# A change to a kernel

A Trainium2 kernel in raw Bass. Each change is traced through the code before it is run; then its result is given, and at the end why.

## The inputs

From the reference program:

~~~python
kernel_name = 'mk_vit_tower_d1_tok_img4096_r4_6351e1'
~~~

The reference program's inputs, by name, type and shape:

~~~text
x: float32 [32, 128, 64, 2]
L0_tok_log_dt: float32 [128]
L0_tok_B: float32 [128, 64, 2]
L0_tok_inv_A_real: float32 [128, 64]
L0_tok_A_imag: float32 [128, 64]
L0_attn_weight: float32 [1024, 1024]
L0_attn_bias: float32 [1024]
L0_ffn_W: float32 [1024, 1024]
L0_ffn_b: float32 [1024]
L0_ffn_A: float32 [4, 8, 1024]
L0_ffn_Bm: float32 [4, 1024, 8]
L0_ffn_Wr: float32 [4, 1024]
~~~

## The kernel

This version passes the check below. Parts that the changes do not touch are left out, as marked.

~~~python
from contextlib import ExitStack
from math import factorial, log, pi
import concourse.bass as bass
from concourse import mybir
F32 = mybir.dt.float32
F32R = mybir.dt.float32r
F16 = mybir.dt.float16
BF16 = mybir.dt.bfloat16
U32 = mybir.dt.uint32
ALU = mybir.AluOpType
ACT = mybir.ActivationFunctionType
AX = mybir.AxisListType
P = 128
C, H, N = 32, 128, 64
L = 1024
E, R = 4, 8
ER = E * R
G = ER + E
KB = L // P
HT = 8
TT = HT * C
TILES = H // HT
SUB = TT // P
HS = P // C
KL = 3 * ER + 2
HALF = L // 2
# ... lines 27 to 35 left out
LN2 = log(2)
LN2_HI = 0.693359375
LN2_LO = LN2 - LN2_HI
EXPS = 14
# ... lines 40 to 45 stand in the diff
PRE = EXPS + 40
def at_least(engine, semaphore, value):
    if isinstance(value, int) and value <= 0:
        return
    engine.wait_ge(semaphore, value)
def program(nc, x, log_dt, B, inv_A_real, A_imag, attn_w, attn_b, ffn_w, ffn_b, lora_a, lora_b,
            gate_w, out):
    with ExitStack() as ctx:
        def sb(name, shape, dt=F32):
            return ctx.enter_context(nc.sbuf_tensor(name, shape, dt))
        def sem(name):
            return ctx.enter_context(nc.semaphore(name))
        wa_hi = sb("wa_hi", [P, KB, L], F16)
        wa_lo = sb("wa_lo", [P, KB, L], F16)
        wf_hi = sb("wf_hi", [P, KB, L], F16)
        wf_lo = sb("wf_lo", [P, KB, L], F16)
        wg = sb("wg", [P, KB, 2, G], F16)
        lb = sb("lb", [KL, L], F32R)
        ident = sb("ident", [P, P])
# ... lines 65 to 79 left out
        scale = sb("scale", [P, 2])
# ... lines 81 to 92 left out
        h2_tok = sb("h2_tok", [P, SUB, L])
        xn = sb("xn", [P, L])
        x2 = sb("x2", [P, SUB, L])
# ... lines 96 to 102 left out
        lora_split = sb("lora_split", [P, KL], F32R)
        lora_t = sb("lora_t", [KL, P], F32R)
        params = sb("params", [P, 1280])
        spare = sb("spare", [P, L])
        stage = sb("stage", [P, KB, L])
# ... lines 108 to 114 stand in the diff
            return x1[:, :].bitcast(F16).rearrange("p (s k t) -> p s k t", s=2, k=KB)[:, part, :, :]
        def x2_part(i, part):
            return x2[:, i, :].bitcast(F16).rearrange("p (s k t) -> p s k t", s=2, k=KB)[:, part, :, :]
        ps_g1 = ctx.enter_context(nc.psum_tensor("ps_g1", [P, 2, HALF], F32))
        ps_g2 = ctx.enter_context(nc.psum_tensor("ps_g2", [P, 2, HALF], F32))
        ps_a = ctx.enter_context(nc.psum_tensor("ps_a", [P, 2, HALF], F32))
        ps_x = ctx.enter_context(nc.psum_tensor("ps_x", [P, HALF], F32))
        ps_p = ctx.enter_context(nc.psum_tensor("ps_p", [P, HALF], F32))
        def whole(ps):
            return ps[:, :, :].rearrange("p a b -> p (a b)")
# ... lines 125 to 134 left out
        s_wload = [sem(f"weight_block_loaded_{n}") for n in range(2 * KB)]
        s_wg = sem("lora_a_loaded")
        s_wgn = sem("lora_a_loaded_for_norm")
        s_norm = sem("weight_squares_summed")
# ... lines 139 to 145 stand in the diff
        s_wg_t = sem("lora_a_transposed")
        s_wg_hi = sem("lora_a_hi_done")
        s_wg_lo = sem("lora_a_lo_done")
        s_lb = sem("lora_b_loaded")
        s_lbn = sem("lora_b_split")
        s_lbt = sem("lora_b_transposed")
        s_lb_sb = sem("lora_b_copied")
        s_x = sem("x_loaded")
        s_xt = sem("x_transposed")
# ... lines 155 to 159 left out
        s_frac = sem("turn_fractions_ready")
# ... lines 161 to 165 left out
        s_m = sem("m_ready")
# ... lines 167 to 173 left out
        s_xn1, s_xn2 = sem("normalised1_ready"), sem("normalised2_ready")
        s_hi1, s_hi2 = sem("x1_hi_ready"), sem("x2_hi_ready")
        s_lo1, s_lo2 = sem("x1_lo_ready"), sem("x2_lo_ready")
        s_x1, s_x2 = sem("x1_transposed"), sem("x2_transposed")
        s_g1 = sem("attn_product_done")
        s_h2 = sem("h2_ready")
# ... lines 180 to 191 left out
        attn_rows = attn_w.rearrange("(j p) i -> j p i", p=P)
        ffn_rows = ffn_w.rearrange("(j p) i -> j p i", p=P)
        attn_slots = [h2_tok[:, 0, :], h2_tok[:, 1, :], xn[:, :], x2[:, 0, :], x2[:, 1, :], result[:, 0, :],
                      result[:, 1, :], spare[:, :]]
# ... lines 196 to 210 stand in the diff
                "m_im": m_im[:, :, :].rearrange("p a b -> p (a b)")}
        used = dict.fromkeys(area, 0)
        def scratch(where, *shape):
# ... lines 214 to 244 left out
        lbn = params[:, KB * ER:KB * (ER + KL)].bitcast(F32R).rearrange("p (a b) -> p a b", b=KL)
# ... lines 246 to 254 left out
        def _(sp):
            for dst, src in ((ldt, log_dt.rearrange("(h a) -> h a", a=1)), (ia, inv_A_real), (ai, A_imag),
                             (bb, B)):
                sp.dma_start(dst, src).then_inc(s_small, 16)
            def load_x(T):
                at_least(sp, s_xt, T)
# ... lines 261 to 266 stand in the diff
                sp.dma_start_transpose(x1_part(0), by_token(x1_tok[:, :], 0)).then_inc(s_x1, 16)
                sp.wait_ge(s_lo1, 2 * t + i + 1)
                sp.dma_start_transpose(x1_part(1), by_token(x1_tok[:, :], 1)).then_inc(s_x1, 16)
            def turn_x2(t, i):
                at_least(sp, s_g2, 2 * t + i - 1)
                sp.wait_ge(s_hi2, 2 * t + i + 1)
                sp.dma_start_transpose(x2_part(i, 0), by_token(x2_tok, 0)).then_inc(s_x2, 16)
                sp.wait_ge(s_lo2, 2 * t + i + 1)
                sp.dma_start_transpose(x2_part(i, 1), by_token(x2_tok, 1)).then_inc(s_x2, 16)
            def store(t, i):
                sp.wait_ge(s_result, 2 * t + i + 1)
                for q in range(HS):
                    sp.dma_start(out_rows[HT * t + HS * i + q, :, :], result[q * C:(q + 1) * C, i, :])\
                        .then_inc(s_out[i], 16)
            def load_lora_a(rows, landed):
                sp.dma_start(rows[0:ER, :], lora_a.rearrange("e r i -> (e r) i")).then_inc(landed, 16)
                sp.dma_start(rows[ER:G, :], gate_w).then_inc(landed, 16)
            for n in range(KB):
                sp.dma_start(raw_block(n), attn_rows[n]).then_inc(s_wload[n], 16)
            load_x(0)
            sp.dma_start(bias_bc[:, :], attn_b.unsqueeze(0).broadcast_to((P, L))).then_inc(s_bias, 16)
            for n in range(KB, 2 * KB):
                sp.dma_start(raw_block(n), ffn_rows[n - KB]).then_inc(s_wload[n], 16)
            sp.wait_ge(s_pre_dve, PRE)
            load_lora_a(wg_norm_rows, s_wgn)
            sp.wait_ge(s_pre_pe, 2)
            for j in range(KB):
                sp.dma_start(lbm[:, j, :].rearrange("p (e r) -> p e r", e=E),
                             lora_b[:, j * P:(j + 1) * P, :].rearrange("e p r -> p e r")).then_inc(s_lb, 16)
            sp.dma_start(lbb, ffn_b.rearrange("(j p) -> p j", p=P),
                         allow_slow_non_contiguous=True).then_inc(s_lb, 16)
# ... lines 298 to 306 stand in the diff
            turn_x2(0, 1)
            for t in range(1, TILES):
                for i in range(SUB):
# ... lines 310 to 317 left out
            for o in range(2):
                sp.wait_ge(s_result_last, o + 1)
                for q in range(HS if o == 0 else 2):
                    sp.dma_start(out_rows[HT * t + HS + q, :, o * HALF:(o + 1) * HALF],
                                 result[q * C:(q + 1) * C, 1, o * HALF:(o + 1) * HALF]).then_inc(s_out[1], 16)
            sp.wait_ge(s_out[0], 64 * TILES)
            sp.wait_ge(s_out[1], 64 * (TILES - 1) + 128)
        @block.tensor
        def _(pe):
            def turn_x(T):
                pe.wait_ge(s_x, 64 * T + 64)
                at_least(pe, s_xt_sb, T)
                for part in range(2):
                    for i in range(SUB):
                        rows = x_raw[:, i, :, :].rearrange("p d (n r) -> p r (d n)", r=2)[:, part, :]
                        mm = pe.transpose(ps_x[:, part * TT + i * P:part * TT + (i + 1) * P], rows,
                                          ident[:, :])
                mm.then_inc(s_xt, 1)
            def s4(T, i):
                if isinstance(T, int) and (T, i) == (0, 0):
                    pe.wait_ge(s_u_0, 1)
                else:
                    pe.wait_ge(s_u, T + 1)
                pe.wait_ge(s_m, 2 * T + i + 1)
                at_least(pe, s_xn1, 2 * T + i)
                for a in range(KB):
                    for q in range(HS):
                        mm = pe.matmul(ps_a[q * C:(q + 1) * C, a // 4, (a % 4) * P:(a % 4 + 1) * P],
                                       m[:, i, q, a * C:(a + 1) * C], u[:, HS * i + q, :], start=True, stop=True)
                mm.then_inc(s_s4, 1)
            def attn_part(t, i, ks, halves=(0, 1)):
                for k in ks:
                    for part, ws in ((0, wa_hi), (0, wa_lo), (1, wa_hi)):
                        for o in halves:
                            mm = pe.matmul(ps_g1[:, o, :], x1_part(part)[:, k, :], ws[:, k, o * HALF:(o + 1) * HALF],
                                           start=k == 0 and part == 0 and ws is wa_hi,
                                           stop=k == KB - 1 and part == 1)
                return mm
            def attn(t, i):
                pe.wait_ge(s_x1, 32 * (2 * t + i + 1))
                at_least(pe, s_h2, 2 * t + i)
                attn_part(t, i, range(KB)).then_inc(s_g1, 1)
            def add_squares(rows, ps_low, ps_high, first, last):
                for k in range(KB):
                    part = rows[:, k * P:(k + 1) * P]
                    mm = pe.matmul((ps_low, ps_high)[k // 4][:, k % 4 * P:(k % 4 + 1) * P], part, part,
                                   start=first and k % 4 == 0, stop=last and k % 4 == 3)
                return mm
            def square_attn(first, end):
                for n in range(first, end):
                    pe.wait_ge(s_wload[n], 16)
                    mm = add_squares(raw_block(n), ps_g2[:, 0, :], ps_g2[:, 1, :], n == 0, n == KB - 1)
                if end == KB:
                    mm.then_inc(s_norm, 1)
            def square_ffn(first, end):
                for n in range(first, end):
                    pe.wait_ge(s_wload[n], 16)
                    add_squares(raw_block(n), ps_x, ps_p, n == KB, False)
            def square_lora_a():
# ... lines 377 to 383 stand in the diff
                mm.then_inc(s_wt, 1)
            def project(t, i):
                pe.wait_ge(s_x2, 32 * (2 * t + i + 1))
                at_least(pe, s_lora_sb, 2 * t + i)
                x2_hi, x2_lo = x2_part(i, 0), x2_part(i, 1)
                for k in range(KB):
                    pe.matmul(ps_p[:, 0:2 * G], x2_hi[:, k, :], wg[:, k, :, :].rearrange("p a b -> p (a b)"),
                              start=k == 0, stop=False)
                    mm = pe.matmul(ps_p[:, 0:G], x2_lo[:, k, :], wg_hi[:, k, :], start=False, stop=k == KB - 1)
                mm.then_inc(s_proj, 1)
            def ffn_part(t, i, ks):
                if 0 in ks:
                    at_least(pe, s_result, 2 * t + i)
                x2_hi, x2_lo = x2_part(i, 0), x2_part(i, 1)
                for k in ks:
                    for xs, ws in ((x2_hi, wf_hi), (x2_hi, wf_lo), (x2_lo, wf_hi)):
                        for o in range(2):
                            pe.matmul(ps_g2[:, o, :], xs[:, k, :], ws[:, k, o * HALF:(o + 1) * HALF],
                                      start=k == 0 and xs is x2_hi and ws is wf_hi, stop=False)
            def turn_lora(t, i):
                pe.wait_ge(s_soft, 6 * (2 * t + i) + 6)
                pe.transpose(ps_p[0:KL, P:2 * P], lora_split[:, :].bitcast(F32), ident[:, :])\
                    .then_inc(s_lora_t, 1)
            def ffn_end(t, i):
                pe.wait_ge(s_lora_sb, 2 * t + i + 1)
                for o in range(2):
                    mm = pe.matmul(ps_g2[:, o, :], lora_t[:, :], lb[:, o * HALF:(o + 1) * HALF],
                                   start=False, stop=True)
                mm.then_inc(s_g2, 1)
# ... lines 413 to 425 stand in the diff
            pe.wait_ge(s_const, 3)
            pe.wait_ge(s_pre_dve, EXPS + 1)
            pe.transpose(ps_p[:, 0:P], zr.rearrange("p a b -> p (a b)"), ident[:, :]).then_inc(s_pre_pe, 1)
            pe.wait_ge(s_pre_dve, EXPS + 8)
            pe.transpose(ps_a[:, 0, 0:P], zt.rearrange("p a b -> p (a b)"), ident[:, :]).then_inc(s_pre_pe, 1)
            square_attn(2, KB)
            turn_x(0)
            pe.wait_ge(s_pre_act, 6)
            for first, dst, ready in ((0, ps_g1, PRE - 1), (N, ps_a, PRE)):
                pe.wait_ge(s_pre_dve, ready)
                for a in range(KB):
                    mm = pe.transpose(dst[:, a // 4, (a % 4) * P:(a % 4 + 1) * P], qn[:, a, first:first + 2 * N],
                                      ident[:, :])
                mm.then_inc(s_pre_pe, 1)
            pe.wait_ge(s_q, 1)
            turn_weight(0)
            pe.wait_ge(s_xt_sb, 1)
            pe.wait_ge(s_pre_act, 3)
            square_ffn(KB, KB + 2)
            pe.wait_ge(s_diag, 1)
# ... lines 446 to 507 stand in the diff
            def step(t, i):
                b = before(t, i)
                s4(*after(t, i))
                attn(t, i)
                project(*b)
                ffn_part(*b, range(0, 6))
                turn_lora(*b)
                ffn_part(*b, range(6, KB))
                ffn_end(*b)
            with pe.Fori(1, TILES - 1) as t:
                turn_x(t + 1)
# ... lines 519 to 529 left out
            pe.wait_ge(s_h2, 2 * TILES)
            for o in range(2):
# ... lines 532 to 539 left out
                pe.matmul(ps_g1[:, o, :], lora_t[:, :], lb[:, cols], start=False, stop=True).then_inc(s_g2_last, 1)
        @block.scalar
        def _(act):
            def copy_x(T):
                act.wait_ge(s_xt, T + 1)
                at_least(act, s_terms, 4 * T)
                act.activation(x_t[:, :, :].rearrange("p a b -> p (a b)"), ps_x[:, :], ACT.Copy)\
                    .then_inc(s_xt_sb, 1)
            def phases(T):
                for k in range(HT):
                    a = act.activation(phase[:, k, :], steps_b[:, :], ACT.Identity,
                                       scale=z_turn[:, T * HT + k:T * HT + k + 1], bias=quarter[:, :])
                a.then_inc(s_quarter, 1)
# ... lines 553 to 556 left out
            def second_decays():
                act.wait_ge(s_u, 1)
                for k in range(HT):
                    a = act.activation(decay[:, k, :], steps_b[:, :], ACT.Exp, scale=z_re[:, HT + k:HT + k + 1])
                a.then_inc(s_decay, 1)
# ... lines 562 to 568 left out
            def sines(T):
                act.wait_ge(s_frac, T + 1)
                act.activation(turn[:, :, :], turn[:, :, :], ACT.Sin, scale=-BELOW_TWO_PI).then_inc(s_sin, 1)
                act.preload_act_table_set("natural_log_exp_and_others")
# ... lines 573 to 580 left out
            def rstd_guess(T, i, stat, ready, log, done):
                act.wait_ge(ready, 2 * T + i + 1)
                act.activation(stat[:, 3:4], stat[:, 2:3], ACT.Ln, bias=eps[:, :], scale=1 / L).then_inc(log, 1)
                act.wait_ge(log, 2 * T + i + 1)
                act.activation(stat[:, 4:5], stat[:, 3:4], ACT.Exp, scale=-0.5).then_inc(done, 1)
            def high_1(T, i):
                act.wait_ge(s_xn1, 2 * T + i + 1)
                at_least(act, s_x1, 32 * (2 * T + i))
                act.activation(by_token(x1_tok[:, :], 0), y[:, :], ACT.Copy).then_inc(s_hi1, 1)
            def high_2(t, i):
                act.wait_ge(s_xn2, 2 * t + i + 1)
                at_least(act, s_x2, 32 * (2 * t + i))
                act.activation(by_token(x2_tok, 0), xn[:, :], ACT.Copy).then_inc(s_hi2, 1)
            def gate_exp(t, i):
# ... lines 595 to 608 stand in the diff
            act.wait_ge(s_pre_dve, EXPS + 1)
            act.activation(th, zr[:, 0, :], ACT.Tanh, scale=0.5).then_inc(s_pre_act, 1)
            act.activation(ex, zr[:, 0, :], ACT.Exp).then_inc(s_pre_act, 1)
            act.wait_ge(s_pre_pe, 1)
            act.activation(z_re[:, :], ps_p[:, 0:P], ACT.Copy).then_inc(s_pre_act, 1)
# ... lines 614 to 622 left out
            act.activation(cs, ph_k, ACT.Sin, bias=half_pi[:, :], scale=-BELOW_TWO_PI).then_inc(s_pre_act, 1)
            act.wait_ge(s_pre_pe, 2)
            act.activation(z_turn[:, :], ps_a[:, 0, 0:P], ACT.Copy).then_inc(s_pre_act, 1)
            act.wait_ge(s_pre_act, 6)
            phases(0)
            copy_x(0)
            act.wait_ge(s_bias, 16)
            act.activation(bias_bc[:, :], bias_bc[:, :], ACT.Copy, accum_out=bias_stat[:, 0:1])\
                .then_inc(s_bias_act, 1)
            act.wait_ge(s_pre_pe, 3)
            act.activation(q1[:, :, :].rearrange("p a b -> p (a b)"), whole(ps_g1), ACT.Copy).then_inc(s_q, 1)
            act.wait_ge(s_pre_pe, 4)
            act.activation(q2[:, :, :].rearrange("p a b -> p (a b)"), whole(ps_a), ACT.Copy).then_inc(s_q, 1)
            sines(0)
            first_decays(1)
# ... lines 638 to 677 stand in the diff
            def step(t, i, waves):
                n = after(t, i)
                square_1(*n)
                rstd_guess(*n, stat_1, s_ssq1, s_log1, s_y1)
# ... lines 682 to 685 left out
                if waves:
                    sines(t + 1)
# ... lines 688 to 707 left out
        def _(pool):
            pool.memset(ident[:, :], 0.0).then_inc(s_wall, 1)
# ... lines 710 to 720 left out
            def waves(T):
                pool.wait_ge(s_frac, T)
# ... lines 723 to 735 left out
        def _(dve):
# ... lines 737 to 818 left out
            def round_turns(T):
                dve.wait_ge(s_quarter, T + 1)
                dve.tensor_scalar(turn[:, :, :], phase[:, :, :], MAGIC, MAGIC, ALU.add, ALU.subtract)\
                    .then_inc(s_round, 1)
                dve.wait_ge(s_round, T + 1)
                dve.tensor_tensor(turn[:, :, :], turn[:, :, :], phase[:, :, :], ALU.subtract).then_inc(s_frac, 1)
            def make_u(T):
                dve.wait_ge(s_sin, T + 1)
                dve.wait_ge(s_decay, T + 1)
                at_least(dve, s_s4, 2 * T)
# ... lines 829 to 833 left out
                dve.tensor_tensor(u[:, heads, :], decay[:, heads, :], turn[:, heads, :], ALU.mult)\
                    .then_inc((s_u_0, s_u)[half], 1)
            def make_m(T, i):
# ... lines 837 to 842 stand in the diff
                    f = (q1, q2)[part][:, :, columns(T, i)].rearrange("p a h -> p h a")\
                        .unsqueeze(3).broadcast_to((P, HS, KB, C))
                    if isinstance(T, int) and J == 0:
                        dve.wait_ge(s_q, part + 1)
                    dve.tensor_tensor(dst.rearrange("p h (a c) -> p h a c", a=KB), c, f, ALU.mult)\
                        .then_inc(s_terms, 1)
                dve.wait_ge(s_terms, 2 * J + 2)
                dve.tensor_tensor(m[:, i, :, :], m[:, i, :, :], m_im[:, :, :], ALU.add).then_inc(s_m, 1)
            def keep_h(T, i):
                J = 2 * T + i
                dve.wait_ge(s_s4, J + 1)
                dve.scalar_tensor_tensor(out=h_tok[:, i, :], in0=whole(ps_a), scalar=1.0, in1=bias_bc[:, :],
                                         op0=ALU.mult, op1=ALU.add, accum_out=stat_1[:, 0:1]).then_inc(s_htok, 1)
                dve.wait_ge(s_htok, J + 1)
                dve.tensor_scalar(stat_1[:, 1:2], stat_1[:, 0:1], -1 / L, bias_stat[:, 3:4], ALU.mult, ALU.add)\
                    .then_inc(s_nm1, 1)
            def newton(J, stat, guess, step_done):
                dve.wait_ge(guess, J + 1)
                dve.tensor_scalar(stat[:, 5:6], stat[:, 2:3], 1 / L, EPS, ALU.mult, ALU.add).then_inc(step_done, 1)
                dve.wait_ge(step_done, 4 * J + 1)
                dve.tensor_scalar(stat[:, 6:7], stat[:, 4:5], stat[:, 4:5], stat[:, 5:6], ALU.mult, ALU.mult)\
                    .then_inc(step_done, 1)
                dve.wait_ge(step_done, 4 * J + 2)
                dve.tensor_scalar(stat[:, 6:7], stat[:, 6:7], -0.5 * XSCALE, 1.5 * XSCALE, ALU.mult, ALU.add)\
                    .then_inc(step_done, 1)
                dve.wait_ge(step_done, 4 * J + 3)
                dve.tensor_scalar(stat[:, 7:8], stat[:, 6:7], stat[:, 4:5], None, ALU.mult).then_inc(step_done, 1)
                dve.wait_ge(step_done, 4 * J + 4)
            def normalise_1(T, i):
                J = 2 * T + i
                newton(J, stat_1, s_y1, s_nw1)
                at_least(dve, s_lo1, J)
                dve.tensor_scalar(y[:, :], whole(ps_a), stat_1[:, 1:2], stat_1[:, 7:8],
                                  ALU.add, ALU.mult).then_inc(s_xn1, 1)
            def low_1(T, i):
                dve.wait_ge(s_hi1, 2 * T + i + 1)
                at_least(dve, s_x1, 32 * (2 * T + i))
                dve.tensor_tensor(by_token(x1_tok[:, :], 1), y[:, :], by_token(x1_tok[:, :], 0), ALU.subtract)\
                    .then_inc(s_lo1, 1)
            def keep_h2(t, i):
                j = 2 * t + i
                dve.wait_ge(s_g1, j + 1)
                at_least(dve, s_result, j - 1)
                dve.scalar_tensor_tensor(out=h2_tok[:, i, :], in0=whole(ps_g1), scalar=unscale[:, 0:1],
                                         in1=h_tok[:, i, :], op0=ALU.mult, op1=ALU.add,
                                         accum_out=stat_2[:, 0:1]).then_inc(s_h2, 1)
                dve.wait_ge(s_h2, j + 1)
                dve.tensor_scalar(stat_2[:, 1:2], stat_2[:, 0:1], -1 / L, None, ALU.mult).then_inc(s_nm2, 1)
            def normalise_2(t, i):
                j = 2 * t + i
                newton(j, stat_2, s_y2, s_nw2)
                at_least(dve, s_lo2, j)
                dve.tensor_scalar(xn[:, :], h2_tok[:, i, :], stat_2[:, 1:2], stat_2[:, 7:8], ALU.add, ALU.mult)\
                    .then_inc(s_xn2, 1)
            def low_2(t, i):
                dve.wait_ge(s_hi2, 2 * t + i + 1)
                at_least(dve, s_x2, 32 * (2 * t + i))
                dve.tensor_tensor(by_token(x2_tok, 1), xn[:, :], by_token(x2_tok, 0), ALU.subtract)\
                    .then_inc(s_lo2, 1)
            def gate_begin(t, i):
                k = 6 * (2 * t + i)
                dve.wait_ge(s_proj, 2 * t + i + 1)
                dve.tensor_copy(proj[:, :], ps_p[:, 0:G]).then_inc(s_proj_sum, 1)
                dve.wait_ge(s_proj_sum, 2 * (2 * t + i) + 1)
                dve.tensor_tensor(proj[:, :], proj[:, :], ps_p[:, G:2 * G], ALU.add).then_inc(s_proj_sum, 1)
                dve.wait_ge(s_proj_sum, 2 * (2 * t + i) + 2)
                dve.tensor_reduce(stat_g[:, 0:1], proj[:, ER:G], AX.X, ALU.max).then_inc(s_soft, 1)
                dve.wait_ge(s_soft, k + 1)
                dve.tensor_scalar(stat_g[:, 1:2], stat_g[:, 0:1], unscale[:, 1:2], -1.0, ALU.mult, ALU.mult)\
                    .then_inc(s_soft, 1)
            def gate_end(t, i):
                k = 6 * (2 * t + i)
                dve.wait_ge(s_gexp, 2 * t + i + 1)
                dve.reciprocal(stat_g[:, 3:4], stat_g[:, 2:3]).then_inc(s_soft, 1)
                dve.wait_ge(s_soft, k + 3)
                dve.scalar_tensor_tensor(out=lora[:, :].rearrange("p (e r) -> p e r", e=E),
                                         in0=proj[:, 0:ER].rearrange("p (e r) -> p e r", e=E),
                                         scalar=stat_g[:, 3:4],
                                         in1=gates[:, :].unsqueeze(2).broadcast_to((P, E, R)), op0=ALU.mult,
                                         op1=ALU.mult).then_inc(s_soft, 1)
                dve.wait_ge(s_soft, k + 4)
                at_least(dve, s_lora_t, 2 * t + i)
                dve.tensor_copy(lora_split[:, 0:2 * ER].rearrange("p (a b) -> p a b", a=2),
                                lora[:, :].unsqueeze(1).broadcast_to((P, 2, ER))).then_inc(s_soft, 1)
                dve.wait_ge(s_soft, k + 5)
                dve.tensor_tensor(lora_split[:, 2 * ER:3 * ER], lora[:, :],
                                  lora_split[:, 0:ER].bitcast(F32), ALU.subtract).then_inc(s_soft, 1)
            def copy_lora(t, i):
                dve.wait_ge(s_lora_t, 2 * t + i + 1)
                at_least(dve, s_g2, 2 * t + i)
                dve.tensor_copy(lora_t[:, :], ps_p[0:KL, P:2 * P]).then_inc(s_lora_sb, 1)
            def finish(t, i):
                dve.wait_ge(s_g2, 2 * t + i + 1)
                at_least(dve, s_out[i], 64 * t)
                dve.scalar_tensor_tensor(out=result[:, i, :], in0=whole(ps_g2), scalar=unscale[:, 1:2],
                                         in1=h2_tok[:, i, :], op0=ALU.mult, op1=ALU.add).then_inc(s_result, 1)
            def weight_norms(k, pieces):
                dve.wait_ge(s_norm, k + 1)
                for j, ps in enumerate(pieces):
                    cols = slice(j * ps.shape[1], (j + 1) * ps.shape[1])
                    blocks = ps.shape[1] // P
                    a = dve.scalar_tensor_tensor(out=y[:, cols].rearrange("p (k o) -> p k o", o=P),
                                                 in0=ps.rearrange("p (k o) -> p k o", o=P), scalar=1.0,
                                                 in1=ident[:, :].unsqueeze(1).broadcast_to((P, blocks, P)),
                                                 op0=ALU.mult, op1=ALU.mult, accum_out=norms[:, 2 * k + j:2 * k + j + 1])
                a.then_inc(s_diag, 1)
                dve.wait_ge(s_diag, k + 1)
                dve.tensor_reduce(top[:, k, 0:1], norms[:, 2 * k:2 * k + len(pieces)], AX.X, ALU.max)\
                    .then_inc(s_top, 1)
            def split_scales(k):
                pw, sc, un = power[:, k:k + 1], scale[:, k:k + 1], unscale[:, k:k + 1]
                dve.wait_ge(s_wall, k + 2)
                dve.tensor_scalar(pw, top[:, k, 1:2], 1e-30, None, ALU.max).then_inc(s_power, 1)
                dve.wait_ge(s_power, 5 * k + 1)
                dve.tensor_scalar(pw.bitcast(U32), pw.bitcast(U32), 1, EXPONENT, ALU.logical_shift_right,
                                  ALU.bitwise_and)\
                    .then_inc(s_power, 1)
                dve.wait_ge(s_power, 5 * k + 2)
                dve.reciprocal(sc, pw).then_inc(s_power, 1)
                dve.wait_ge(s_power, 5 * k + 3)
# ... lines 963 to 977 stand in the diff
                at_least(dve, s_out[1], 64 * (TILES - 1))
                dve.scalar_tensor_tensor(out=result[:, 1, cols], in0=ps_g1[:, o, :], scalar=unscale[:, 1:2],
                                         in1=h2_tok[:, 1, cols], op0=ALU.mult, op1=ALU.add)\
                    .then_inc(s_result_last, 1)
            def split_lora_b():
                dve.wait_ge(s_lb, 16 * (KB + 1))
                dve.tensor_scalar(lbm, lbm, LORA_SCALE, None, ALU.mult)
                dve.tensor_scalar(lbb, lbb, bias_stat[:, 1:2], None, ALU.subtract).then_inc(s_lbn, 1)
                dve.wait_ge(s_lbn, 1)
                dve.tensor_copy(lbn[:, :, 0:ER], lbm)
                dve.tensor_copy(lbn[:, :, 2 * ER:3 * ER], lbm)
                dve.tensor_copy(lbn[:, :, KL - 2:KL - 1], lbb.unsqueeze(2)).then_inc(s_lbn, 1)
                dve.wait_ge(s_lbn, 2)
                dve.tensor_tensor(lbn[:, :, ER:2 * ER], lbm, lbn[:, :, 0:ER].bitcast(F32), ALU.subtract)
                dve.tensor_tensor(lbn[:, :, KL - 1:KL], lbb.unsqueeze(2), lbn[:, :, KL - 2:KL - 1].bitcast(F32),
                                  ALU.subtract).then_inc(s_lbn, 1)
            round_turns(0)
            dve.wait_ge(s_pre_dve, PRE)
            weight_norms(0, [whole(ps_g2)])
            make_m(0, 0)
            make_first_u(0)
            dve.wait_ge(s_bias_act, 1)
            dve.tensor_scalar(bias_stat[:, 1:2], bias_stat[:, 0:1], -1 / L, None, ALU.mult).then_inc(s_bias_dve, 1)
            split_scales(0)
            dve.wait_ge(s_bias_act, 2)
# ... lines 1003 to 1050 stand in the diff
                keep_h(*n)
                if following:
                    make_m(t + 1, i)
                normalise_1(*n)
                if waves:
                    round_turns(t + 1)
# ... lines 1057 to 1060 left out
                gate_begin(*b)
                normalise_2(t, i)
# ... lines 1063 to 1099 left out
~~~

## The check

Each version is built for the chip and then run in the instruction-level simulator with its race detector on. The run must end, and the outputs must be finite and agree with the reference within bounds. A version can fail by a data race, a semaphore race, a deadlock, NaN or inf, wrong values, a read of memory that it has not written, or a refusal by the build. The simulator fills memory that was never written with NaN and refuses most reads of bytes that still belong to an earlier tile. The race detector takes semaphore waits and drains, with what follows from them, as order. Queue order serves between TensorE's matmuls and transposes, except in the row-tile case below; on another engine it does not order a compute instruction's write after an earlier compute instruction's read, whatever the distance. It also counts as data races, when nothing orders them, two engines on one PSUM bank and 32-partition quadrant, reads included; two matmuls from different row tiles of one tiling mode into one bank and quadrant; and two Pool instructions in which different Q7 cores both read or both write the same 16 partitions, the cores being counted from each operand's start partition. A wait on an engine's compute instruction covers its earlier compute instructions. Most reads of SBUF or PSUM bytes last written under another tensor's name are refused, padding included.

## Change 1, to the kernel above

~~~diff
--- before.py
+++ after.py
@@ -40,6 +40,7 @@
 NOT_SIGN = 0x7FFFFFFF
 EXPONENT = 0x7F800000
 ROOT = 2.0 ** 64
+SPLITS = (0, 1, 2, 3, 8, 4, 9, 5, 6, 10, 7, 11, 12, 13, 14, 15)
 BELOW_PI = 3.1415925
 BELOW_TWO_PI = 6.283185
 NA = KB + 2
@@ -108,7 +109,7 @@
         wg_hi, wg_lo = wg[:, :, 0, :], wg[:, :, 1, :]
         proj = params[:, 1100:1100 + G]
         turn, u = turn_u[:, 0, :, :], turn_u[:, 1, :, :]
-        x2_tok = stage[:, 0, :]
+        x2_tok = stage[:, KB - 2, :]
         def by_token(buffer, part):
             return buffer.bitcast(F16).rearrange("p (s l) -> p s l", s=2)[:, part, :]
         def x1_part(part):
@@ -139,7 +140,8 @@
         s_diag = sem("weight_norms_read")
         s_top = sem("weight_top_over_blocks")
         s_wall = sem("weight_top_over_partitions")
-        s_wt = sem("weight_block_transposed")
+        s_wt = sem("attn_weight_block_transposed")
+        s_wf, s_wf_0 = sem("ffn_weight_transposed"), sem("first_ffn_rows_transposed")
         s_power = sem("weight_power_done")
         s_whi = sem("weight_hi_done")
         s_wlo = sem("weight_lo_done")
@@ -196,15 +198,21 @@
         wg_rows, wg_norm_rows = spare[0:G, :], x1[0:G, :]
         def raw_block(n):
             return attn_slots[n] if n < KB else stage[:, n - KB, :]
-        def weight_columns(n, part, ks):
-            w = ((wa_hi, wa_lo), (wf_hi, wf_lo))[n // KB][part]
-            return w[:, ks, n % KB * P:(n % KB + 1) * P]
-        def turned_pieces(n):
-            ps = (ps_g1, ps_g2, ps_g1, ps_g2, ps_a, ps_g2, ps_g2, None,
-                  ps_g2, None, ps_g2, None, ps_a, ps_g2, None, ps_g2)[n]
+        def attn_columns(n, part, ks):
+            return (wa_hi, wa_lo)[part][:, ks, n * P:(n + 1) * P]
+        def attn_pieces(n):
+            ps = (ps_g1, ps_g2, ps_g1, ps_g2, ps_a, None, ps_g2, None)[n]
             if ps is None:
                 return [(ps_x[:, :], slice(0, 4)), (ps_p[:, :], slice(4, KB))]
             return [(whole(ps), slice(0, KB))]
+        def ffn_split(n, part):
+            if n < KB + 2:
+                return by_token((h2_tok, x2)[n - KB][:, 1, :], part)
+            return by_token(stage[:, n - KB - 2, :], part)
+        def ffn_columns(n, part):
+            return (wf_hi, wf_lo)[part][:, :, (n - KB) * P:(n - KB + 1) * P]
+        def split_done(n):
+            return SPLITS.index(n) + 1
         area = {"y": y[:, :], "x1_tok": x1_tok[:, :], "params": params[:, :], "x1": x1[:, :],
                 "m": m[:, :, :, :].rearrange("p a b c -> p (a b c)"),
                 "h_tok": h_tok[:, :, :].rearrange("p a b -> p (a b)"),
@@ -261,6 +269,12 @@
                 for i in range(SUB):
                     for twice in range(2):
                         sp.dma_start(x_raw[:, i, twice, :], x_rows[columns(T, i), :, :]).then_inc(s_x, 16)
+            def turn_weights(first, end):
+                for n in range(first, end):
+                    for part, ready in enumerate((s_whi, s_wlo)):
+                        sp.wait_ge(ready, split_done(n))
+                        sp.dma_start_transpose(ffn_columns(n, part), ffn_split(n, part))\
+                            .then_inc(s_wf_0 if n == KB else s_wf, 16)
             def turn_x1(t, i):
                 at_least(sp, s_g1, 2 * t + i)
                 sp.wait_ge(s_hi1, 2 * t + i + 1)
@@ -298,9 +312,12 @@
             sp.wait_ge(s_norm, 2)
             turn_x1(0, 0)
             load_x(1)
+            turn_weights(KB, KB + 3)
             sp.wait_ge(s_wt, KB)
             load_lora_a(wg_rows, s_wg)
+            turn_weights(KB + 3, KB + 4)
             turn_x1(0, 1)
+            turn_weights(KB + 4, 2 * KB)
             turn_x2(0, 0)
             load_x(2)
             turn_x1(1, 0)
@@ -377,7 +394,7 @@
                 pe.wait_ge(s_wgn, 32)
                 add_squares(wg_norm_rows, ps_x, ps_p, False, True).then_inc(s_norm, 1)
             def turn_weight(n):
-                for ps, ks in turned_pieces(n):
+                for ps, ks in attn_pieces(n):
                     for k in range(ks.start, ks.stop):
                         mm = pe.transpose(ps[:, (k - ks.start) * P:(k - ks.start + 1) * P],
                                           raw_block(n)[:, k * P:(k + 1) * P], ident[:, :])
@@ -413,13 +430,13 @@
             def turn_lora_a():
                 pe.wait_ge(s_wg, 32)
                 for k in range(KB):
-                    mm = pe.transpose(ps_a[:, 0, k * G:(k + 1) * G], wg_rows[:, k * P:(k + 1) * P], ident[0:G, 0:G])
+                    mm = pe.transpose(ps_p[:, k * G:(k + 1) * G], wg_rows[:, k * P:(k + 1) * P], ident[0:G, 0:G])
                 mm.then_inc(s_wg_t, 1)
             def turn_lora_b():
                 pe.wait_ge(s_lbn, 3)
                 for o in range(2):
                     for j in range(4):
-                        mm = pe.transpose(ps_a[0:KL, o, j * P:(j + 1) * P], lbn[:, 4 * o + j, :].bitcast(F32),
+                        mm = pe.transpose(ps_g2[0:KL, o, j * P:(j + 1) * P], lbn[:, 4 * o + j, :].bitcast(F32),
                                           ident[:, :])
                     mm.then_inc(s_lbt, 1)
             square_attn(0, 2)
@@ -446,62 +463,40 @@
             turn_weight(1)
             pe.wait_ge(s_q, 2)
             s4(0, 0)
-            square_ffn(KB + 2, KB + 5)
-            pe.wait_ge(s_wlo, 1)
+            square_ffn(KB + 2, 2 * KB)
+            square_lora_a()
+            pe.wait_ge(s_wlo, split_done(0))
             turn_weight(2)
-            square_ffn(KB + 5, 2 * KB)
-            square_lora_a()
-            pe.wait_ge(s_wlo, 2)
+            pe.wait_ge(s_wlo, split_done(1))
             turn_weight(3)
             pe.wait_ge(s_xn1, 1)
             turn_weight(4)
+            pe.wait_ge(s_diag, 2)
+            turn_weight(5)
             pe.wait_ge(s_x1, 32)
-            pe.wait_ge(s_wlo, 4)
+            pe.wait_ge(s_wlo, split_done(3))
             attn_part(0, 0, range(0, 1), (0,))
-            turn_weight(5)
+            turn_weight(6)
             attn_part(0, 0, range(1, 5), (0,))
-            pe.wait_ge(s_wlo, 5)
+            pe.wait_ge(s_wlo, split_done(4))
             s4(0, 1)
             attn_part(0, 0, range(5, KB), (0,))
-            pe.wait_ge(s_wlo, 6)
-            turn_weight(6)
-            pe.wait_ge(s_diag, 2)
+            pe.wait_ge(s_wlo, split_done(5))
             turn_weight(7)
-            pe.wait_ge(s_wlo, KB)
-            attn_part(0, 0, range(0, 2), (1,))
-            turn_weight(8)
-            turn_weight(9)
-            attn_part(0, 0, range(2, KB), (1,)).then_inc(s_g1, 1)
-            pe.wait_ge(s_wlo, 9)
-            turn_weight(10)
-            pe.wait_ge(s_wlo, 10)
-            turn_weight(11)
-            pe.wait_ge(s_xn1, 2)
-            turn_weight(12)
-            pe.wait_ge(s_x1, 64)
-            pe.wait_ge(s_h2, 1)
-            attn_part(0, 1, range(0, 2))
-            pe.wait_ge(s_wlo, 11)
-            turn_weight(13)
-            attn_part(0, 1, range(2, 4))
-            pe.wait_ge(s_wlo, 12)
-            turn_weight(14)
-            pe.wait_ge(s_wlo, 13)
+            pe.wait_ge(s_wlo, split_done(7))
+            attn_part(0, 0, range(KB), (1,)).then_inc(s_g1, 1)
+            turn_x(1)
             turn_lora_a()
-            attn_part(0, 1, range(4, 6))
-            pe.wait_ge(s_wlo, 14)
-            turn_weight(15)
+            attn(0, 1)
+            turn_lora_b()
+            s4(1, 0)
+            pe.wait_ge(s_wg_hi, 1)
             pe.wait_ge(s_wg_lo, 1)
-            turn_lora_b()
-            attn_part(0, 1, range(6, KB)).then_inc(s_g1, 1)
-            pe.wait_ge(s_wlo, 15)
-            turn_x(1)
             project(0, 0)
-            pe.wait_ge(s_wlo, 2 * KB)
-            ffn_part(0, 0, range(0, 4))
             pe.wait_ge(s_lb_sb, 2)
-            s4(1, 0)
-            ffn_part(0, 0, range(4, 6))
+            pe.wait_ge(s_wf_0, 32)
+            pe.wait_ge(s_wf, 32 * (KB - 1))
+            ffn_part(0, 0, range(0, 6))
             turn_lora(0, 0)
             ffn_part(0, 0, range(6, KB))
             ffn_end(0, 0)
@@ -595,14 +590,22 @@
                 act.wait_ge(s_soft, 6 * (2 * t + i) + 2)
                 act.activation(gates[:, :], proj[:, ER:G], ACT.Exp, scale=unscale[:, 1:2], bias=stat_g[:, 1:2],
                                accum_out=stat_g[:, 2:3]).then_inc(s_gexp, 1)
-            def weight_hi(first, end):
-                for n in range(first, end):
-                    act.wait_ge(s_power, 5 * (n // KB) + 5)
+            def attn_hi(*blocks):
+                for n in blocks:
+                    act.wait_ge(s_power, 5)
                     act.wait_ge(s_wt, n + 1)
-                    for ps, ks in turned_pieces(n):
-                        a = act.activation(weight_columns(n, 0, ks), ps.rearrange("p (k o) -> p k o", o=P), ACT.Copy,
-                                           scale=scale[:, n // KB:n // KB + 1])
+                    for ps, ks in attn_pieces(n):
+                        a = act.activation(attn_columns(n, 0, ks), ps.rearrange("p (k o) -> p k o", o=P), ACT.Copy,
+                                           scale=scale[:, 0:1])
                     a.then_inc(s_whi, 1)
+            def ffn_hi(*blocks):
+                for n in blocks:
+                    act.wait_ge(s_power, 10)
+                    if n < KB + 2:
+                        act.wait_ge(s_wt, (2, 5)[n - KB])
+                    else:
+                        act.wait_ge(s_wlo, split_done(n - 2))
+                    act.activation(ffn_split(n, 0), raw_block(n), ACT.Copy, scale=scale[:, 1:2]).then_inc(s_whi, 1)
             act.preload_act_table_set("exp_and_others")
             act.wait_ge(s_fill, 1)
             act.wait_ge(s_small, 64)
@@ -638,40 +641,41 @@
             act.wait_ge(s_bias_dve, 1)
             act.activation(bias_bc[:, :], bias_bc[:, :], ACT.Identity, bias=bias_stat[:, 1:2],
                            accum_out=bias_stat[:, 2:3]).then_inc(s_bias_act, 1)
-            weight_hi(0, 2)
+            attn_hi(0, 1)
             square_1(0, 0)
             rstd_guess(0, 0, stat_1, s_ssq1, s_log1, s_y1)
             high_1(0, 0)
-            weight_hi(2, 6)
-            weight_hi(6, 7)
+            attn_hi(2, 3)
+            ffn_hi(8)
+            attn_hi(4)
+            ffn_hi(9)
+            attn_hi(5, 6)
+            act.wait_ge(s_frac, 1)
+            phases(1)
             square_1(0, 1)
             rstd_guess(0, 1, stat_1, s_ssq1, s_log1, s_y1)
-            weight_hi(7, KB)
+            ffn_hi(10)
+            attn_hi(7)
             high_1(0, 1)
-            weight_hi(KB, KB + 2)
+            ffn_hi(11, 12)
+            copy_x(1)
+            second_decays()
             square_2(0, 0)
             rstd_guess(0, 0, stat_2, s_ssq2, s_log2, s_y2)
-            weight_hi(KB + 2, KB + 4)
-            act.wait_ge(s_wt, KB + 1)
+            ffn_hi(13, 14, 15)
+            act.wait_ge(s_wlo, split_done(14))
             high_2(0, 0)
-            weight_hi(KB + 4, KB + 6)
+            sines(1)
             act.wait_ge(s_wg_t, 1)
-            act.activation(wg_hi, ps_a[:, 0, 0:KB * G].rearrange("p (k o) -> p k o", o=G), ACT.Copy,
+            act.activation(wg_hi, ps_p[:, 0:KB * G].rearrange("p (k o) -> p k o", o=G), ACT.Copy,
                            scale=scale[:, 1:2]).then_inc(s_wg_hi, 1)
-            weight_hi(KB + 6, KB + 7)
-            act.wait_ge(s_frac, 1)
-            phases(1)
             for o in range(2):
                 act.wait_ge(s_lbt, o + 1)
-                act.activation(lb[:, o * HALF:(o + 1) * HALF], ps_a[0:KL, o, :], ACT.Copy).then_inc(s_lb_sb, 1)
-            weight_hi(KB + 7, 2 * KB)
-            copy_x(1)
-            second_decays()
-            sines(1)
-            gate_exp(0, 0)
+                act.activation(lb[:, o * HALF:(o + 1) * HALF], ps_g2[0:KL, o, :], ACT.Copy).then_inc(s_lb_sb, 1)
             square_1(1, 0)
             rstd_guess(1, 0, stat_1, s_ssq1, s_log1, s_y1)
             high_1(1, 0)
+            gate_exp(0, 0)
             square_2(0, 1)
             rstd_guess(0, 1, stat_2, s_ssq2, s_log2, s_y2)
             high_2(0, 1)
@@ -837,6 +841,8 @@
                 J = 2 * T + i
                 dve.wait_ge(s_xt_sb, T + 1)
                 at_least(dve, s_s4, J - 1)
+                if isinstance(T, int):
+                    at_least(dve, s_m, J)
                 for part, dst in enumerate((m[:, i, :, :], m_im[:, :, :])):
                     c = x_t[:, part, i * P:(i + 1) * P].rearrange("p (h c) -> p h c", h=HS)\
                         .unsqueeze(2).broadcast_to((P, HS, KB, C))
@@ -963,15 +969,19 @@
                 dve.tensor_scalar(sc, sc, WSCALE / ROOT, None, ALU.mult).then_inc(s_power, 1)
                 dve.tensor_scalar(un, pw, ROOT / (WSCALE * XSCALE), None, ALU.mult).then_inc(s_power, 1)
                 dve.wait_ge(s_power, 5 * k + 5)
-            def weight_lo(first, end):
-                for n in range(first, end):
-                    dve.wait_ge(s_whi, n + 1)
-                    for ps, ks in turned_pieces(n):
-                        a = dve.scalar_tensor_tensor(out=weight_columns(n, 1, ks),
-                                                     in0=ps.rearrange("p (k o) -> p k o", o=P),
-                                                     scalar=scale[:, n // KB:n // KB + 1],
-                                                     in1=weight_columns(n, 0, ks), op0=ALU.mult, op1=ALU.subtract)
+            def attn_lo(*blocks):
+                for n in blocks:
+                    dve.wait_ge(s_whi, split_done(n))
+                    for ps, ks in attn_pieces(n):
+                        a = dve.scalar_tensor_tensor(out=attn_columns(n, 1, ks),
+                                                     in0=ps.rearrange("p (k o) -> p k o", o=P), scalar=scale[:, 0:1],
+                                                     in1=attn_columns(n, 0, ks), op0=ALU.mult, op1=ALU.subtract)
                     a.then_inc(s_wlo, 1)
+            def ffn_lo(*blocks):
+                for n in blocks:
+                    dve.wait_ge(s_whi, split_done(n))
+                    dve.scalar_tensor_tensor(out=ffn_split(n, 1), in0=raw_block(n), scalar=scale[:, 1:2],
+                                             in1=ffn_split(n, 0), op0=ALU.mult, op1=ALU.subtract).then_inc(s_wlo, 1)
             def finish_last(o):
                 cols = slice(o * HALF, (o + 1) * HALF)
                 dve.wait_ge(s_g2_last, o + 1)
@@ -1003,48 +1013,53 @@
             dve.tensor_scalar(bias_stat[:, 3:4], bias_stat[:, 2:3], 1 / L, None, ALU.mult).then_inc(s_bias_dve, 1)
             dve.wait_ge(s_bias_dve, 2)
             keep_h(0, 0)
-            weight_lo(0, 2)
+            attn_lo(0, 1)
             normalise_1(0, 0)
             low_1(0, 0)
-            weight_lo(2, 5)
+            dve.wait_ge(s_lo1, 1)
+            weight_norms(1, [ps_x[:, :], ps_p[:, :]])
+            attn_lo(2, 3)
+            split_scales(1)
+            ffn_lo(8)
             make_first_u(1)
             make_m(0, 1)
-            weight_lo(5, 6)
-            dve.wait_ge(s_lo1, 1)
-            weight_norms(1, [ps_x[:, :], ps_p[:, :]])
+            attn_lo(4)
+            ffn_lo(9)
+            attn_lo(5)
             keep_h(0, 1)
-            weight_lo(6, KB)
-            split_scales(1)
+            attn_lo(6)
+            ffn_lo(10)
+            attn_lo(7)
             normalise_1(0, 1)
+            ffn_lo(11)
             low_1(0, 1)
-            weight_lo(KB, KB + 2)
+            round_turns(1)
+            ffn_lo(12)
+            dve.wait_ge(s_wf_0, 32)
             keep_h2(0, 0)
-            weight_lo(KB + 2, KB + 3)
-            normalise_2(0, 0)
-            weight_lo(KB + 3, KB + 4)
-            low_2(0, 0)
-            weight_lo(KB + 4, KB + 6)
-            dve.wait_ge(s_wg_hi, 1)
-            dve.scalar_tensor_tensor(out=wg_lo, in0=ps_a[:, 0, 0:KB * G].rearrange("p (k o) -> p k o", o=G),
-                                     scalar=scale[:, 1:2], in1=wg_hi, op0=ALU.mult, op1=ALU.subtract)\
-                .then_inc(s_wg_lo, 1)
             split_lora_b()
             dve.tensor_scalar(lora_split[:, KL - 2:KL], ones[:, 0:2], scale[:, 1:2], XSCALE, ALU.mult, ALU.mult)\
                 .then_inc(s_lbn, 1)
-            weight_lo(KB + 6, 2 * KB)
-            round_turns(1)
+            ffn_lo(13, 14)
+            normalise_2(0, 0)
+            ffn_lo(15)
+            low_2(0, 0)
             make_m(1, 0)
             make_u(1)
-            gate_begin(0, 0)
-            gate_end(0, 0)
+            dve.wait_ge(s_wg_hi, 1)
+            dve.scalar_tensor_tensor(out=wg_lo, in0=ps_p[:, 0:KB * G].rearrange("p (k o) -> p k o", o=G),
+                                     scalar=scale[:, 1:2], in1=wg_hi, op0=ALU.mult, op1=ALU.subtract)\
+                .then_inc(s_wg_lo, 1)
+            make_m(1, 1)
             keep_h(1, 0)
-            copy_lora(0, 0)
-            make_m(1, 1)
             normalise_1(1, 0)
             low_1(1, 0)
+            gate_begin(0, 0)
             keep_h2(0, 1)
+            gate_end(0, 0)
             normalise_2(0, 1)
             low_2(0, 1)
+            copy_lora(0, 0)
             def step(t, i, following, waves):
                 n, b = after(t, i), before(t, i)
                 finish(t - 1, i)
~~~

### Trace

1. The hunks in order.
 - `SPLITS` is a new order of 16 blocks.
 - `x2_tok` moves from stage block 0 to stage block KB-2 = 6.
 - Semaphores: `s_wt` now counts attn only; `s_wf` and `s_wf_0` are new.
 - Helpers: `attn_columns`, `attn_pieces`, `ffn_split`, `ffn_columns`, `split_done`.
 - SP: `turn_weights` does DMA transposes into wf_hi/wf_lo.
 - PE: ffn transposes removed; lora_a moves to ps_p, lora_b to ps_g2; the prologue is reordered.
 - ACT: `attn_hi`, `ffn_hi`, new order.
 - DVE: a wait on `s_m` in `make_m`; `attn_lo`, `ffn_lo`, new order.

2. Does each producer match SPLITS = 0,1,2,3,8,4,9,5,6,10,7,11,...,15? ACT emits 0,1 | 2,3 | 8 | 4 | 9 | 5,6 | 10 | 7 | 11,12 | 13,14,15, which matches. DVE emits 0,1 | 2,3 | 8 | 4 | 9 | 5 | 6 | 10 | 7 | 11 | 12 | 13,14 | 15, the same. So `split_done` is an exact count on both semaphores.

3. Where do the ffn splits land? Block 8 goes to h2_tok[:,1,:], 9 to x2[:,1,:], and 10..15 to stage 0..5, which held raw 8..13. L fp32 per partition is 2L F16, so hi and lo fit.
 - h2_tok[:,1] is attn slot 1. `ffn_hi(8)` waits `s_wt` >= 2, so block 1 is transposed. The square reads of block 1 precede that on PE.
 - x2[:,1] is slot 4. `ffn_hi(9)` waits `s_wt` >= 5, so block 4 is transposed.
 - Block 10 overwrites raw 8: it waits `s_wlo` >= split_done(8) = 5, and `ffn_lo(8)` is the last reader. PE squares read raw 8..15 before `square_lora_a`, and `s_power` >= 10 follows `s_norm` 2. Blocks 11..15 wait on lo of n-2 likewise. Closed.

4. x2_tok = stage 6, raw 14. `high_2(0,0)` waits `s_wlo` >= split_done(14) = 15, so raw 14 is dead. `low_2` writes the lo half after `s_hi2`. Closed. `high_2`'s Copy reads xn, which is slot 2, with `s_xn2` in front. `normalise_2(0,0)` writes xn: the last PE reads of slot 2 came in turn_weight(2), and keep_h2's `s_g1` wait covers them.

5. Who overwrites h2_tok[:,1] and x2[:,1] afterwards? `keep_h2(0,1)` writes h2_tok[:,1,:], whose last reader is the transpose DMA of block 8. DVE has `dve.wait_ge(s_wf_0, 32)` before keep_h2(0,0); block 8 alone increments `s_wf_0`, twice by 16, so 32 means both landed. x2[:,1] is written by turn_x2(0,1) on SP. PE waits `s_wf` >= 32*7 before ffn_part(0,0). For turn_x2(0,1), `s_hi2` >= 2 follows ACT high_2(0,1), which waits `s_xn2` 2. That follows normalise_2(0,1), after DVE's gate_end(0,0), gate_begin(0,0) and `s_proj` 1. `project(0,0)` comes before the PE wait on `s_wf`, so that chain does not contain the wait. What else orders block 9's DMA read against the x2[:,1] DMA write?
 - `s_wlo`/`s_whi` order only the issue of the DMA.
 - turn_weights(8,11) includes block 9, and both its parts increment `s_wf`.
 - turn_x2(0,1) has `at_least(sp, s_g2, 0)`, which is nothing, then `s_hi2` >= 2 and `s_lo2` >= 2.

6. Follow that pair more closely. The block 9 transposes are issued on SP, reading x2[:,1,:] parts 0 and 1. Later on SP, `turn_x2(0, 1)` writes x2_part(1,0), all on x2[:,1,:]. Same queue, but the Trainium skill states that two DMAs through the same engine are not ordered; a later descriptor completing guarantees only that the earlier one has finished reading on the same engine. The detector takes waits and drains. Does any wait on `s_wf` come before the write? PE's `pe.wait_ge(s_wf, 32 * (KB - 1))` precedes ffn_part(0,0), turn_lora(0,0) and its `s_lora_t`. DVE order at the tail: gate_end(0,0), normalise_2(0,1), low_2(0,1), copy_lora(0,0). The `s_lora_t` wait is in copy_lora, after low_2(0,1). So `s_lo2` = 2 does not depend on `s_lora_t`. keep_h2(0,1) waits `s_g1` >= 2, signalled by attn(0,1), before PE's `s_wf` wait. `s_wf_0` covers block 8 only. ACT: high_2(0,1) follows gate_exp(0,0), which needs `s_soft` 2.

7. Could a wait on a later SP DMA cover it? `s_x1` 64 is met by turn_x1(0,1), and `s_x2` 32 by turn_x2(0,0), both issued after block 9's DMA. The skill says completion is not FIFO per issuing engine. It does say the semaphore write is strongly ordered after earlier writes of that SDMA engine, and both transposes are of one shape on all the engines. Whether the detector takes queue order between transposes of one DMA queue is open. "A wait on an engine's compute instruction covers its earlier compute instructions" is said of engines; for DMAs nothing printed says so.

8. The same question for stage blocks: x2_tok = stage 6 is never a split destination. Stage 0..5 is not written later in the printed code. bias and `lbm` are in params.

9. Were PSUM neighbours kept apart?
 - turn_weight(5) uses ps_x/ps_p after `s_diag` 2, the norms read. turn_weight(7) reuses them after `s_wlo` split_done(5).
 - turn_weight(6) on ps_g2 follows split_done(3) = 4.
 - s4(0,1) on ps_a follows lo of 4.
 - turn_x(1) on ps_x and turn_lora_a on ps_p follow lo of 7.
 - turn_lora_b on ps_g2 comes after lo of 6, implied by 7.
 - project(0,0) on ps_p waits `s_wg_hi` and `s_wg_lo`.
 - ffn_part on ps_g2 waits `s_lb_sb` 2.
 - s4(1,0) on ps_a waits `s_xn1` >= 2.
 - attn halves of ps_g1: half 0 starts after `s_wlo` 4, when blocks 0 and 2 have been read. Columns 0..511 need blocks 0..3.

10. Is there a deadlock? attn(0,1) needs `s_x1` 64 and `s_h2` 1. turn_x1(0,1) on SP sits behind turn_weights(11,12): lo of 11, which DVE runs before low_1(0,1). keep_h2(0,0) needs `s_g1` 1, `s_wf_0` and the ACT `s_y1` chain, all earlier. turn_weights(12,16) needs lo 15: DVE normalise_2(0,0) needs `s_y2` 1, which ACT gives after copy_x(1), `s_xt` 2 and second_decays (`s_u` 1). load_x(1) precedes on SP. ffn_hi(14) waits lo 12 and ffn_hi(15) waits lo 13; DVE ffn_lo(13,14) runs before normalise_2, so `high_2`'s wait of 15 is met. sines(1) needs `s_frac` 2, done. make_u(1) waits `s_sin` 2, then wg_lo waits `s_wg_hi`, which ACT issues after sines. gate_begin needs `s_proj`: `s_lora`, `s_wg` and turn_x2(0,0) are all behind turn_weights, satisfied. wg_rows sits in spare, slot 7, with `s_wt` >= KB. ACT lb copies need `s_lbt`, from PE's turn_lora_b, which waits `s_lbn` 3 from split_lora_b earlier. square_1(1,0) needs keep_h(1,0), and s4(1,0) needs `s_m` 3 and `s_u` 2. No cycle.

11. make_m(1,0) with J = 2 needs `s_m` >= 2 before it rewrites m_im, closing the in-order WAR. make_m(1,1) with J = 3 waits `s_s4` 2, and `s_m` 3. phases(1) rewrites phase after `s_frac` 1. round_turns(1) rewrites turn: make_first_u's reads are on DVE itself, and queue order does not order a write after an earlier read there. ACT's second_decays waits `s_u` 1; round_turns(1) waits `s_quarter` 2 only. DVE keep_h(0,1) waits `s_s4` 2, though; PE's s4(0,1) waits `s_u` >= 1. That orders it.

12. Does y get a similar guard? weight_norms(1) writes y after `s_lo1` 1, ACT's high_1 read included. normalise_1(0,1) follows `s_diag`.

13. Weighing: counts, PSUM hand-overs and the deadlock walk close. The riskiest access is turn_x2(0,1) writing x2[:,1,:] behind block 9's transpose read, with no direct `s_wf` wait in front. Its order rests on same-queue successors and waits such as `s_x2` 32 reached by a later transpose of the same SP queue, which PE takes before project(0,0), hence before `s_hi2` 2. If that carries the earlier DMA's read, as the skill says an SDMA engine's later completion implies earlier reads finished, the pair is ordered. The steady loop rests on the same kind of chain only through real waits. Forecast: a pass is somewhat likelier than not, with a data race on x2[:,1,:] as the alternative.

Verdict before the run: it passes the check (chance of passing: 57 in 100).

### Result

The version passed the check. It also gave the right result on a Trainium2 chip.

## Why change 1 passed

A near version failed with a data race:

~~~text
PsumBankConflict: PSUM bank conflict (core 0): Activation READ(ps_x) and the earlier PE WRITE(ps_x) both use PSUM bank 6, partitions 0-31, and nothing orders them: the earlier instruction is PE instruction #314 and engine Activation is only synchronized with PE instructions through #310.
Prior Instruction I-1042 :  PE Matmult out=[dt.float32@ps_x_set+384:[[512, 128], [1, 128]]] in=[dt.float32@ident_set:[[128, 128], [1, 128]], dt.float32@x_raw_set+257:[[512, 128], [2, 128]]] start_tensor_calc=True stop_tensor_calc=True is_transpose=True tile_size=(128, 128) tile_position=(0, 0)  update:S[x_transposed]++1
[cut]
~~~

From that version to this one (the hunks that bear on the fault; 7 others are left out):

~~~diff
--- before.py
+++ after.py
@@ -483,18 +484,18 @@
             pe.wait_ge(s_wlo, split_done(5))
             turn_weight(7)
-            turn_x(1)
             pe.wait_ge(s_wlo, split_done(7))
             attn_part(0, 0, range(KB), (1,)).then_inc(s_g1, 1)
+            turn_x(1)
             turn_lora_a()
             attn(0, 1)
             turn_lora_b()
+            s4(1, 0)
             pe.wait_ge(s_wg_hi, 1)
             pe.wait_ge(s_wg_lo, 1)
             project(0, 0)
             pe.wait_ge(s_lb_sb, 2)
-            pe.wait_ge(s_wf, 32 * KB)
-            ffn_part(0, 0, range(0, 4))
-            s4(1, 0)
-            ffn_part(0, 0, range(4, 6))
+            pe.wait_ge(s_wf_0, 32)
+            pe.wait_ge(s_wf, 32 * (KB - 1))
+            ffn_part(0, 0, range(0, 6))
             turn_lora(0, 0)
             ffn_part(0, 0, range(6, KB))
~~~

The place that broke in the near version is the hand-over of `ps_x`. In `attn_pieces(7)` the `ps` is None, so `turn_weight(7)` puts weight block 7 in `ps_x` and `ps_p`. `attn_hi(7)` on ACT and `attn_lo(7)` on DVE both read it there. Then `turn_x(1)` writes `ps_x`; its own waits, on `s_x` and `s_xt_sb`, cover neither read.

Here `pe.wait_ge(s_wlo, split_done(7))` stands before `turn_x(1)`. `split_done(7)` is 11. `attn_lo(7)` waits for the same count of `s_whi` before it increments, so the wait covers both readers.

In the near version `turn_x(1)` came straight after `turn_weight(7)`, ahead of that wait. Its message names an Activation read and a PE write of `ps_x`. The write at `ps_x_set+384` is the last of `turn_x`'s four transposes. ACT was synchronized through PE #310, and four more end at #314, which fits `s_wt` at 8 marking the end of `turn_weight(7)`. The read is likely `attn_hi(7)`.

The rule, in the account of the check above and on the PSUM skill page, is that two engines on one bank and quadrant need an order between them.

The trace in hindsight. The forecast was right. No step that the verdict rests on is found false. Step 10 does list an `s_lora` behind `s_proj`, which no printed line names; `project(0, 0)` waits for no such count, since its `at_least(pe, s_lora_sb, 2 * t + i)` is given 0. Step 9 decided it with "turn_x(1) on ps_x and turn_lora_a on ps_p follow lo of 7", an order that the near version lacked for `turn_x(1)`, where the wait came only after it, though the step did not name the ACT read and gave it one clause. Steps 5 to 7 and 13 left x2[:,1,:] open: block 9's transpose read against `turn_x2(0, 1)`. The pass settles that the checker accepts that order; which edge it used is not shown. Step 7's "on all the engines" is a guess, since no printed line gives the transposes' engine count. Step 8's "`lbm` are in params" rests on left-out lines.

To carry over. When a TensorE write into a reused PSUM bank moves among the prologue's blocks, check that the wait covering every earlier reader of that bank, on ACT and on DVE, still stands before it.
